# A change to a kernel

A Trainium2 kernel in Tile for eight cores. Each change is traced through the code before it is run; then its result is given, and at the end why.

## The reference

~~~python
import numpy as np
import jax
import jax.numpy as jnp
def _softmax(x, axis=-1):
    return jax.nn.softmax(x, axis=axis)
def _gelu(x):
    return jax.nn.gelu(x, approximate=True)
def _silu(x):
    return jax.nn.silu(x)
def _sigmoid(x):
    return jax.nn.sigmoid(x)
def _layernorm(x, axis=-1, eps=1e-05):
    m = jnp.mean(x, axis=axis, keepdims=True)
    v = jnp.var(x, axis=axis, keepdims=True)
    return (x - m) / jnp.sqrt(v + eps)
def _scatter_add(tgt, idx, src, axis=0):
    return tgt.at[idx].add(src)
def _segment_sum(src, seg, n):
    return jax.ops.segment_sum(src, seg, n)
kernel_name = 'mk_prb_d1_jaxref_r8_6be1d0'
def setup_float32(seed: int=0):
    np.random.seed(seed)
    _w = jnp.asarray
    def _L0_attn_setup():
        import jax, jax.numpy as jnp
        import numpy as np
        import math
        HIDDEN = 128
        HEADS = 16
        HEAD_DIM = HIDDEN // HEADS
        B, S = (2, 256)
        def _xavier(key, shape):
            fan_in, fan_out = (shape[1], shape[0])
            limit = math.sqrt(6.0 / (fan_in + fan_out))
            return jax.random.uniform(key, shape, jnp.float32, -limit, limit)
        key = jax.random.key(0)
        ks = jax.random.split(key, 5)
        x = jax.random.normal(ks[0], (B, S, HIDDEN), jnp.float32)
        Wq = _xavier(ks[1], (HIDDEN, HIDDEN))
        Wk = _xavier(ks[2], (HIDDEN, HIDDEN))
        Wv = _xavier(ks[3], (HIDDEN, HIDDEN))
        Wo = _xavier(ks[4], (HIDDEN, HIDDEN))
        bq = jnp.zeros((HIDDEN,), jnp.float32)
        bk = jnp.zeros((HIDDEN,), jnp.float32)
        bv = jnp.zeros((HIDDEN,), jnp.float32)
        bo = jnp.zeros((HIDDEN,), jnp.float32)
        return {'x': x, 'Wq': Wq, 'bq': bq, 'Wk': Wk, 'bk': bk, 'Wv': Wv, 'bv': bv, 'Wo': Wo, 'bo': bo}
    _L0_attn_in = _L0_attn_setup()
    def _L0_ffn_setup():
        import jax, jax.numpy as jnp
        import numpy as np
        key = jax.random.key(0)
        k1, k2, k3 = jax.random.split(key, 3)
        B, T, D, E = (4, 256, 128, 8)
        x = jax.random.normal(k1, (B, T, D), dtype=jnp.float32)
        gate_w = jax.random.normal(k2, (E, D), dtype=jnp.float32) * (1.0 / np.sqrt(D))
        bound = float(np.sqrt(6.0 / (D + D)))
        We = jax.random.uniform(k3, (E, D, D), dtype=jnp.float32, minval=-bound, maxval=bound)
        return {'x': x, 'gate_w': gate_w, 'We': We}
    _L0_ffn_in = _L0_ffn_setup()
    _d = {'L0_attn_x': _L0_attn_in['x'], 'L0_attn_Wq': _L0_attn_in['Wq'], 'L0_attn_bq': _L0_attn_in['bq'], 'L0_attn_Wk': _L0_attn_in['Wk'], 'L0_attn_bk': _L0_attn_in['bk'], 'L0_attn_Wv': _L0_attn_in['Wv'], 'L0_attn_bv': _L0_attn_in['bv'], 'L0_attn_Wo': _L0_attn_in['Wo'], 'L0_attn_bo': _L0_attn_in['bo'], 'L0_ffn_gate_w': _L0_ffn_in['gate_w'], 'L0_ffn_We': _L0_ffn_in['We']}
    _x0 = _d['L0_attn_x']
    _d['L0_attn_x'] = jax.random.normal(jax.random.fold_in(jax.random.key(0), 1), (32, 256, 128), dtype=_x0.dtype)
    del _x0
    return _d
def reference_float32(L0_attn_x, L0_attn_Wq, L0_attn_bq, L0_attn_Wk, L0_attn_bk, L0_attn_Wv, L0_attn_bv, L0_attn_Wo, L0_attn_bo, L0_ffn_gate_w, L0_ffn_We):
    def _L0_attn_ref(x, Wq, bq, Wk, bk, Wv, bv, Wo, bo):
        import jax, jax.numpy as jnp
        import numpy as np
        import math
        HIDDEN = 128
        HEADS = 16
        HEAD_DIM = HIDDEN // HEADS
        B, S = (2, 256)
        def _xavier(key, shape):
            fan_in, fan_out = (shape[1], shape[0])
            limit = math.sqrt(6.0 / (fan_in + fan_out))
            return jax.random.uniform(key, shape, jnp.float32, -limit, limit)
        b, s, d = x.shape
        h, hd = (HEADS, HEAD_DIM)
        q = (x @ Wq.T + bq).reshape(b, s, h, hd).transpose(0, 2, 1, 3)
        k = (x @ Wk.T + bk).reshape(b, s, h, hd).transpose(0, 2, 1, 3)
        v = (x @ Wv.T + bv).reshape(b, s, h, hd).transpose(0, 2, 1, 3)
        scores = jnp.einsum('bhqd,bhkd->bhqk', q, k) / math.sqrt(hd)
        causal = jnp.tril(jnp.ones((s, s), bool))
        scores = jnp.where(causal, scores, -jnp.inf)
        attn = jax.nn.softmax(scores, axis=-1)
        out = jnp.einsum('bhqk,bhkd->bhqd', attn, v)
        out = out.transpose(0, 2, 1, 3).reshape(b, s, d)
        return out @ Wo.T + bo
    def _L0_ffn_ref(x, gate_w, We):
        import jax, jax.numpy as jnp
        import numpy as np
        top_k = 2
        logits = jnp.einsum('btd,ed->bte', x, gate_w)
        top_val, top_idx = jax.lax.top_k(logits, top_k)
        top_w = jax.nn.softmax(top_val, axis=-1)
        y_all = jnp.einsum('btd,edm->btem', x, We)
        x_experts = jnp.take_along_axis(y_all, top_idx[..., None], axis=2)
        out = jnp.sum(x_experts * top_w[..., None], axis=2)
        return out
    x = L0_attn_x
    xn = _layernorm(x, axis=-1)
    x = x + _L0_attn_ref(xn, L0_attn_Wq, L0_attn_bq, L0_attn_Wk, L0_attn_bk, L0_attn_Wv, L0_attn_bv, L0_attn_Wo, L0_attn_bo) + _L0_ffn_ref(xn, L0_ffn_gate_w, L0_ffn_We)
    return x
_drawn_inputs = setup_float32
def setup_float32(seed=0):
    import zlib
    import numpy as np
    out = dict(_drawn_inputs(seed))
    spreads = {'L0_attn_bq': (0.0, 0.582),
     'L0_attn_bk': (0.0, 0.8),
     'L0_attn_bv': (0.0, 0.1),
     'L0_attn_bo': (0.0, 0.1)}
    factors = {}
    for name, (base, spread) in spreads.items():
        noise = np.random.default_rng([zlib.crc32(name.encode()), seed]).standard_normal(out[name].shape)
        drawn = base * np.exp(spread * noise) if base else spread * noise
        out[name] = jnp.asarray(drawn.astype(out[name].dtype))
    for name, factor in factors.items():
        out[name] = (out[name] * factor).astype(out[name].dtype)
    return out
def setup_inputs():
    return {k: jnp.asarray(v).astype(jnp.bfloat16) for k, v in setup_float32(0).items()}
def reference(**inputs):
    out = reference_float32(**{k: v.astype(jnp.float32) for k, v in inputs.items()})
    return jax.tree.map(lambda v: v.astype(jnp.bfloat16), out)
~~~

## The kernel

This version passes the check below.

~~~python
import numpy as np
import ml_dtypes
from concourse import mybir
import concourse.bass as bass
from concourse.libnrt import (
    PhysicalAddress,
    get_dma_mask_from_physical,
    logical_to_physical_core_id,
)
BF = mybir.dt.bfloat16
F32 = mybir.dt.float32
AF = mybir.ActivationFunctionType
OP = mybir.AluOpType
AX = mybir.AxisListType
NEG = -1e30
def input_shard_spec():
    return {"L0_attn_x": (("core_a", "core_b", "hbm"), None, None)}
def bc(ap, axis, n):
    ap = ap.unsqueeze(axis)
    shape = list(ap.shape)
    shape[axis] = n
    return ap.to_broadcast(shape)
def constants():
    p = np.arange(128)
    ident = np.eye(128)
    r = p % 32
    col = np.arange(128)
    maskl = (r[:, None] == (col % 32)[None, :]).astype(np.float64)
    nat = 2 * (r % 16) + r // 16
    maskr = np.where(nat[:, None] > nat[None, 0:32], NEG, 0.0)
    kmask = ((p[:, None] % 32) // 8 == np.arange(128)[None, :] // 32).astype(np.float64)
    vmask = (p[:, None] // 32 == np.arange(4)[None, :]).astype(np.float64)
    selbo = np.zeros((128, 128))
    selbo[8, :] = 1.0
    ones = np.ones((128, 128))
    parts = dict(ident=ident, maskl=maskl, maskr=maskr, kmask=kmask,
                 vmask=vmask, selbo=selbo, ones=ones)
    off, o = {}, 0
    for k, v in parts.items():
        off[k] = (o, o + v.shape[1])
        o += v.shape[1]
    blob = np.concatenate(list(parts.values()), axis=1).astype(ml_dtypes.bfloat16)
    return blob, off
CHUNKS = [[0, 4], [1, 3], [2, 5, 6, 7]]
PIECES = {0: [(0, 128)], 1: [(32, 32), (64, 64)], 2: [(64, 64)], 3: [(96, 32)]}
def kernel(tc, ins, outs):
    nc = tc.nc
    x = ins["L0_attn_x"]
    out = outs[0]
    blob, off = constants()
    blob_d = nc.inline_tensor(blob.view(np.uint8), name="cblob").bitcast(BF)
    NB = blob.shape[1]
    scale = float(1.0 / np.sqrt(8.0))
    nc.scalar.preload_act_table_set("natural_log_exp_and_others")
    wscr = nc.dram_tensor("wscr", [64, 128], BF)
    with tc.sbuf_pool(name="sb", bufs=1) as sb, tc.sbuf_pool(name="eb", bufs=6) as eb, \
            tc.psum_pool(name="ps", bufs=1) as ps:
        def T(shape, dt, name):
            return sb.tile(shape, dt, name=name)
        xt = T([128, 4, 2, 128], BF, "xt")
        cb = T([128, NB], BF, "cb")
        rows = T([9, 128], BF, "rows")
        w4 = T([128, 4, 128], BF, "w4")
        we = T([128, 8, 128], BF, "we")
        C = {k: cb[:, a:b] for k, (a, b) in off.items()}
        bcol = T([128, 4], BF, "bcol")
        def xload(b0, b1):
            nc.sync.dma_start(out=xt[:, b0:b1].rearrange("p b t d -> p b (t d)"),
                              in_=x[b0:b1].rearrange("b (p t) d -> p b (t d)", t=2))
        def wload(i, n):
            nc.sync.dma_start(out=w4[:, i], in_=ins["L0_attn_" + n][:, :])
        for i, n in enumerate(["bq", "bk"]):
            nc.gpsimd.dma_start(out=bcol[:, i:i + 1], in_=ins["L0_attn_" + n][:].unsqueeze(1))
        xload(0, 1)
        nc.sync.dma_start(out=cb[:], in_=blob_d[:, :])
        wload(1, "Wk")
        wload(0, "Wq")
        xload(1, 4)
        wload(2, "Wv")
        nc.sync.dma_start(out=rows[0:8, :], in_=ins["L0_ffn_gate_w"][:, :])
        wload(3, "Wo")
        nc.sync.dma_start(out=we[:], in_=ins["L0_ffn_We"][:, :, :].rearrange("e d m -> d e m"))
        nc.gpsimd.dma_start(out=bcol[:, 2:3], in_=ins["L0_attn_bv"][:].unsqueeze(1))
        nc.gpsimd.dma_start(out=rows[8:9, :], in_=ins["L0_attn_bo"][:].unsqueeze(0))
        SA = ps.tile([128, 3, 512], F32, name="SA")
        SB = ps.tile([128, 2, 512], F32, name="SB")
        AV = ps.tile([128, 2, 4, 4, 9], F32, name="AV")
        MI = ps.tile([128, 512], F32, name="MI")
        FV = ps.tile([128, 512], F32, name="FV")
        MIb = MI[:].bitcast(BF).rearrange("p (a b) -> p a b", b=128)
        FVb = FV[:].bitcast(BF).rearrange("p (a b) -> p a b", b=128)
        SBb = SB[:].rearrange("p a b -> p (a b)").bitcast(BF).rearrange("p (a b) -> p a b", b=128)
        stats = T([128, 8, 6], F32, "stats")
        mv = T([128, 8, 2], F32, "mv")
        lnv = T([128, 8], F32, "lnv")
        rstd = T([128, 8], F32, "rstd")
        epsc = T([128, 1], F32, "epsc")
        xn = T([128, 8, 128], BF, "xn")
        xT = T([128, 8, 128], BF, "xT")
        xnT = T([128, 4, 8, 2, 16], BF, "xnT")
        wT = T([128, 4, 128], BF, "wT")
        gT = T([128, 8], BF, "gT")
        gc = T([128, 8], F32, "gc")
        ghl = T([128, 16], BF, "ghl")
        bT = T([128, 4], F32, "bT")
        bqs = T([128, 1], F32, "bqs")
        bvb = T([128, 128], BF, "bvb")
        QT = T([128, 4, 256], BF, "QT")
        KT = T([128, 4, 8, 32], BF, "KT")
        Kz = T([128, 4, 8, 128], BF, "Kz")
        Vc = T([128, 4, 32, 9], BF, "Vc")
        Vx = T([128, 4, 32, 4, 9], BF, "Vx")
        vm = T([128, 4], F32, "vm")
        at = T([128, 4, 2, 128], BF, "at")
        attnT = T([128, 4, 256], BF, "attnT")
        rec = T([128, 4, 2, 16], F32, "rec")
        xc = T([128, 4, 256], F32, "xc")
        cbc = T([128, 128], F32, "cbc")
        wbt = T([128, 8, 8, 128], BF, "wbt")
        xs = T([128, 8, 8, 128], BF, "xs")
        yo = T([128, 4, 256], BF, "yo")
        recv = T([128, 8, 4, 256], BF, "recv")
        mm = nc.tensor.matmul
        def ln_stats(b):
            for t in range(2):
                nc.vector.bn_stats(stats[:, 2 * b + t], xt[:, b, t])
            for t in range(2):
                nc.vector.bn_aggr(mv[:, 2 * b + t], stats[:, 2 * b + t])
        def ln_rstd(b0, b1):
            s = slice(2 * b0, 2 * b1)
            nc.scalar.activation(lnv[:, s], mv[:, s, 1], AF.Ln, bias=epsc[:], scale=1.0)
            nc.scalar.activation(rstd[:, s], lnv[:, s], AF.Exp, scale=-0.5)
        def ln_xn(b):
            for i in (2 * b, 2 * b + 1):
                nc.vector.tensor_scalar(xn[:, i], xt[:, b, i % 2], mv[:, i, 0:1], rstd[:, i:i + 1],
                                        OP.subtract, OP.mult)
        def xTrans(b0, b1):
            n = 2 * (b1 - b0)
            for i in range(n):
                nc.tensor.transpose(FVb[:, i], xt[:, b0 + i // 2, i % 2], C["ident"])
            nc.scalar.activation(xT[:, 2 * b0:2 * b1], FVb[:, 0:n], AF.Copy)
        def xnTrans(b):
            for t in range(2):
                nc.tensor.transpose(MIb[:, t], xn[:, 2 * b + t], C["ident"])
            nc.vector.tensor_copy(xnT[:, b].rearrange("d k t p -> d t k p"),
                                  MIb[:, 0:2].rearrange("d t (k p) -> d t k p", p=16))
        def wtr(i, j):
            for k in range(i, j):
                nc.tensor.transpose(SBb[:, k], w4[:, k], C["ident"])
        def wev(i, j, eng=None):
            if eng is None:
                nc.scalar.activation(wT[:, i:j], SBb[:, i:j], AF.Copy)
            else:
                eng.tensor_copy(wT[:, i:j], SBb[:, i:j])
        def wotr():
            nc.tensor.transpose(FVb[:, 0], w4[:, 3], C["ident"])
            nc.vector.tensor_copy(wT[:, 3], FVb[:, 0])
        def bias():
            nc.vector.tensor_copy(bT[:, 0:2], bcol[:, 0:2])
            nc.vector.tensor_scalar(bqs[:], bT[:, 0:1], scale, None, OP.mult)
        def wgate():
            nc.tensor.transpose(FVb[:, 7, 0:8], rows[0:8, :], C["ident"][0:8, 0:8])
            nc.vector.tensor_copy(gT[:], FVb[:, 7, 0:8])
            mm(FV[:, 472:480], lhsT=C["ones"], rhs=gT[:], start=True, stop=True, skip_group_check=True)
            nc.vector.scalar_tensor_tensor(gc[:], FV[:, 472:480], -1.0 / 128.0, gT[:], OP.mult, OP.add)
            nc.vector.tensor_copy(ghl[:, 0:8], gc[:])
            nc.vector.tensor_tensor(ghl[:, 8:16], gc[:], ghl[:, 0:8], OP.subtract)
        def qk(b, split=False):
            r = xnT[:, b].rearrange("d k t p -> d (k t p)")
            mm(MI[:, 256:512], lhsT=wT[:, 1], rhs=r, start=True, stop=True)
            mm(MI[:, 0:256], lhsT=wT[:, 0], rhs=r, start=True, stop=True)
            nc.vector.tensor_scalar(KT[:, b].rearrange("d k p -> d (k p)"), MI[:, 256:512],
                                    bT[:, 1:2], None, OP.add)
            nc.scalar.activation(QT[:, b], MI[:, 0:256], AF.Identity, bias=bqs[:], scale=scale)
            kz = Kz[:, b].rearrange("p k (j c) -> p k j c", j=4)
            km = C["kmask"].rearrange("p (j c) -> p j c", j=4)
            for ks in ([slice(0, 8, 4), slice(1, 4), slice(5, 8)] if split else [slice(0, 8)]):
                n = len(range(8)[ks])
                nc.vector.tensor_tensor(kz[:, ks], bc(KT[:, b, ks], 2, 4), bc(km, 1, n), OP.mult)
        def vproj(b):
            wv = wT[:, 2].rearrange("d (s j e) -> d j s e", s=4, j=4)
            for kb in range(8):
                l = xnT[:, b, kb].rearrange("d t p -> d (t p)")
                for j in range(4):
                    mm(MI[32 * j:32 * j + 32, 32 * kb:32 * kb + 32], lhsT=l, rhs=wv[:, j],
                       start=(kb == 0), stop=(kb == 7), skip_group_check=True)
            nc.vector.tensor_copy(Vc[:, b, :, 0:8], MI[:, 0:256].rearrange("p (a e) -> p a e", e=8))
            for j in range(4):
                eng = nc.vector if (b == 0 and j < 2) else nc.gpsimd
                eng.tensor_scalar(Vx[:, b, :, j], Vc[:, b], vm[:, j:j + 1], 1.0, OP.mult, OP.mult)
        def gates_mm():
            for i in range(8):
                for h in range(2):
                    mm(FV[:, 384 + 8 * i:392 + 8 * i], lhsT=xT[:, i], rhs=ghl[:, 8 * h:8 * h + 8],
                       start=(i == 0 and h == 0), stop=(h == 1), skip_group_check=True)
        def gates():
            V = nc.vector
            z = FV[:, 384:448].rearrange("p (a e) -> p a e", e=8)
            top = T([128, 8, 8], F32, "top")
            dz = T([128, 8, 8], F32, "dz")
            sel = T([128, 8, 8], F32, "sel")
            ez = T([128, 8, 8], F32, "ez")
            sm = T([128, 8], F32, "sm")
            rs = T([128, 8], F32, "rs")
            wb = T([128, 8, 8], BF, "wb")
            for i in range(8):
                V.max(top[:, i], z[:, i])
            V.tensor_tensor(dz[:], z, bc(top[:, :, 0], 2, 8), OP.subtract)
            V.tensor_tensor(sel[:], z, bc(top[:, :, 1], 2, 8), OP.is_ge)
            V.tensor_tensor(dz[:], dz[:], bc(rstd[:], 2, 8), OP.mult)
            nc.scalar.activation(ez[:], dz[:], AF.Exp)
            V.tensor_tensor(ez[:], ez[:], sel[:], OP.mult)
            V.tensor_reduce(sm[:], ez[:], AX.X, OP.add)
            V.reciprocal(rs[:], sm[:])
            V.tensor_tensor(wb[:], ez[:], bc(rs[:], 2, 8), OP.mult)
            self_wb.append(wb)
        self_wb = []
        def wtrans():
            wb = self_wb[0]
            V = nc.vector
            nc.tensor.transpose(FVb[0:64, 6], wb[:].rearrange("p a e -> p (a e)"), C["ident"])
            wts = T([64, 128], BF, "wts")
            V.tensor_copy(wts[:], FVb[0:64, 6])
            nc.sync.dma_start(out=wscr[:, :], in_=wts[:])
            for h in range(4):
                nc.sync.dma_start(
                    out=wbt[:, 2 * h:2 * h + 2].rearrange("p a e q -> p (a e q)"),
                    in_=wscr[16 * h:16 * h + 16, :].rearrange("a q -> (a q)").partition_broadcast(128))
        def xscale(b):
            for i in (2 * b, 2 * b + 1):
                eng = nc.vector if i % 4 != 3 else nc.gpsimd
                eng.tensor_tensor(xs[:, i].rearrange("d e (k p) -> d e k p", p=16),
                                        bc(xnT[:, i // 2, :, i % 2], 1, 8),
                                        wbt[:, i].rearrange("d e (k p) -> d e k p", p=16), OP.mult)
        def resid():
            nc.vector.tensor_copy(bvb[:], bcol[:, 2:3].to_broadcast([128, 128]))
            mm(FV[:, 256:384], lhsT=bvb[:], rhs=wT[:, 3], start=True, stop=False)
            mm(FV[:, 256:384], lhsT=C["selbo"][0:9, :], rhs=rows[:], start=False, stop=True)
            nc.vector.tensor_copy(cbc[:], FV[:, 256:384])
            for b in range(4):
                nc.gpsimd.tensor_tensor(xc[:, b].rearrange("p (t d) -> p t d", t=2), xt[:, b],
                                        bc(cbc[:], 1, 2), OP.add)
        def fill_mm(g, chunks):
            st = (SA, SB)[g % 2]
            m = len(chunks)
            os_ = [0] * m
            depth = max(len(CHUNKS[c]) for (_, c, _) in chunks)
            for n in range(depth):
                for i, (b, c, s) in enumerate(chunks):
                    if n >= len(CHUNKS[c]):
                        continue
                    kb = CHUNKS[c][n]
                    W = 256 - 32 * kb
                    R = slice(32 * s, 32 * s + 32)
                    mm(st[:, i, os_[i]:os_[i] + W], lhsT=Kz[R, b, kb], rhs=QT[R, b, 32 * kb:256],
                       start=(n == 0), stop=False, skip_group_check=True)
                for i, (b, c, s) in enumerate(chunks):
                    if n >= len(CHUNKS[c]):
                        continue
                    R = slice(32 * s, 32 * s + 32)
                    mm(st[:, i, os_[i]:os_[i] + 32], lhsT=C["maskl"][R, :], rhs=C["maskr"][R, :],
                       start=False, stop=True, skip_group_check=True)
                    os_[i] += 256 - 32 * CHUNKS[c][n]
            return None
        def fill_exp(g, chunks, es):
            st = (SA, SB)[g % 2]
            m = len(chunks)
            es[g] = eb.tile([128, 3, 384], BF, name="e")
            nc.scalar.activation(es[g][:, 0:m], st[:, 0:m, 0:384], AF.Exp)
        def av(chunk, ei):
            b, c, s = chunk
            o = 0
            for kb in CHUNKS[c]:
                for qb in range(kb, 8):
                    p0 = 32 * (qb % 4)
                    q = o + 32 * (qb - kb)
                    mm(AV[p0:p0 + 32, qb // 4, s], lhsT=ei[:, q:q + 32], rhs=Vx[:, b, 4 * kb + s],
                       start=(s == 0 and kb == 0 and qb < 4), stop=False, skip_group_check=True)
                o += 256 - 32 * kb
        def norm(b):
            a = AV[:].rearrange("p t s j e -> p t (s j) e")
            nc.vector.reciprocal(rec[:, b], a[:, :, :, 8])
            for t in range(2):
                nc.vector.tensor_tensor(at[:, b, t].rearrange("p (h e) -> p h e", e=8), a[:, t, :, 0:8],
                                        bc(rec[:, b, t], 2, 8), OP.mult)
        def attnt(b):
            for t in range(2):
                nc.tensor.transpose(MIb[:, t], at[:, b, t], C["ident"])
            nc.vector.tensor_copy(attnT[:, b].rearrange("d (t k p) -> d k t p", t=2, p=16),
                                  MIb[:, 0:2].rearrange("d a (k t p) -> d (a k) t p", t=2, p=16))
        def ffn(b, ts=(0, 1)):
            for t in ts:
                i = 2 * b + t
                o = FV[:, 256 + 128 * t:384 + 128 * t]
                for e in range(8):
                    mm(o, lhsT=xs[:, i, e], rhs=we[:, e], start=(t == 0 and e == 0), stop=False,
                       skip_group_check=True)
        def wo(b):
            for t in range(2):
                o = FV[:, 256 + 128 * t:384 + 128 * t]
                mm(o, lhsT=attnT[:, b, 128 * t:128 * t + 128], rhs=wT[:, 3],
                   start=False, stop=True, skip_group_check=True)
            nc.vector.tensor_tensor(yo[:, b], FV[:, 256:512], xc[:, b], OP.add)
        stream = [(b, c, s) for b in range(4) for c in range(3) for s in range(4)]
        fills, i = [], 0
        while i < 48:
            m = 3 if len(fills) % 2 == 0 else 2
            fills.append(stream[i:i + m])
            i += m
        es = {}
        hold = []
        left = [12] * 4
        done = []
        def flush():
            while hold:
                ch, ei = hold[0]
                if ch[0] > 0 and left[ch[0] - 1] == 0 and (ch[0] - 1) not in done:
                    return
                hold.pop(0)
                av(ch, ei)
                left[ch[0]] -= 1
        def finish_norm():
            for b in range(4):
                if left[b] == 0 and b not in done:
                    norm(b)
                    done.append(b)
        BG = {
            0: [lambda: xnTrans(1), gates_mm, lambda: ln_xn(2), lambda: ln_xn(3)],
            1: [lambda: qk(1)],
            2: [gates],
            3: [lambda: vproj(1), wotr],
            4: [lambda: xnTrans(2), resid],
            5: [lambda: qk(2), wtrans],
            7: [lambda: vproj(2), lambda: attnt(0)],
            9: [lambda: xnTrans(3), lambda: xscale(0)],
            10: [lambda: qk(3), lambda: xscale(1)],
            11: [lambda: ffn(0, (0,))],
            12: [lambda: vproj(3), lambda: ffn(0, (1,)), lambda: xscale(2)],
            13: [lambda: attnt(1), lambda: wo(0), lambda: xscale(3)],
            14: [lambda: ffn(1, (0,))],
            15: [lambda: ffn(1, (1,)), lambda: wo(1)],
            16: [lambda: ffn(2, (0,))],
            17: [lambda: attnt(2), lambda: ffn(2, (1,)), lambda: wo(2)],
            18: [lambda: ffn(3)],
        }
        with tc.collective(replica_groups=[list(range(8))], shared_outs=[recv[:]], sems=4) as cc:
            with tc.manual_schedule(engines={mybir.EngineType.PE, mybir.EngineType.Activation}):
                nc.vector.memset(epsc[:], 1e-5)
                nc.gpsimd.memset(Vc[:, :, :, 8:9], 1.0)
                ln_stats(0)
                ln_rstd(0, 1)
                ln_xn(0)
                xTrans(0, 1)
                wtr(0, 2)
                wev(0, 2)
                bias()
                xnTrans(0)
                qk(0, True)
                xTrans(1, 4)
                ln_stats(1)
                wtr(2, 3)
                wev(2, 3, nc.vector)
                fill_mm(0, fills[0])
                ln_rstd(1, 2)
                ln_xn(1)
                wgate()
                nc.vector.tensor_copy(vm[:], C["vmask"])
                vproj(0)
                for g, ch in enumerate(fills):
                    fill_exp(g, ch, es)
                    if g == 0:
                        ln_stats(2)
                        ln_stats(3)
                        ln_rstd(2, 4)
                    if g + 1 < len(fills):
                        fill_mm(g + 1, fills[g + 1])
                    finish_norm()
                    if g > 0:
                        hold.extend((c, es[g - 1][:, i]) for i, c in enumerate(fills[g - 1]))
                        if g >= 3:
                            flush()
                    for fn in BG.get(g, []):
                        fn()
                hold.extend((c, es[len(fills) - 1][:, i]) for i, c in enumerate(fills[-1]))
                flush()
                finish_norm()
                attnt(3)
                wo(3)
            ov = out[:, :, :].rearrange("(r b) (p t) d -> p r b (t d)", b=4, t=2)
            for arm in tc.SwitchCoreId([mybir.EngineType.Pool, mybir.EngineType.SP], n=256):
                rank = arm.logical % 8
                me = logical_to_physical_core_id(arm.logical, arm.node_id_4)
                base = arm.logical - rank
                root = logical_to_physical_core_id(base, arm.node_id_4)
                pa = PhysicalAddress.from_phys(root, node_id=arm.node_id_4)
                if rank == 0:
                    masks = [get_dma_mask_from_physical(
                        logical_to_physical_core_id(base + r, arm.node_id_4), root) for r in range(1, 8)]
                    total = sum(bin(m).count("1") for m in masks)
                    cc.wait_entry_barrier(synchronizes=[recv[:]])
                    for b in range(4):
                        nc.sync.dma_start(out=ov[:, 0, b], in_=yo[:, b])
                        cc.wait_inc(cc.sems[b], total, acquire=[recv[:, 1:8, b]])
                        nc.sync.dma_start(out=ov[:, 1:8, b], in_=recv[:, 1:8, b])
                else:
                    mask = get_dma_mask_from_physical(me, root)
                    for b in range(4):
                        cc.remote_dma(recv[:, rank, b], yo[:, b], remote_sem=cc.sems[b], pid=pa.pnc,
                                      routing_id=pa.rid, dma_engine_mask=mask)
~~~

## The check

Each version is built for the chip and then run in the instruction-level simulator with its race detector on. The run must end, and the outputs must be finite and agree with the reference within bounds. A version can fail by a data race, a semaphore race, a deadlock, NaN or inf, wrong values, a read of memory that it has not written, or a refusal by the build. The simulator fills memory that was never written with NaN and refuses most reads of bytes that still belong to an earlier tile. Tile gives a tile its slot at its first write; tiles of one tag take their slots in the order in which the code first writes them, while other ready work may be reordered; a deadlock over slots is found when the kernel is built.

## Change 1, to the kernel above

~~~diff
--- before.py
+++ after.py
@@ -69,19 +69,20 @@
                               in_=x[b0:b1].rearrange("b (p t) d -> p b (t d)", t=2))
         def wload(i, n):
             nc.sync.dma_start(out=w4[:, i], in_=ins["L0_attn_" + n][:, :])
-        for i, n in enumerate(["bq", "bk"]):
-            nc.gpsimd.dma_start(out=bcol[:, i:i + 1], in_=ins["L0_attn_" + n][:].unsqueeze(1))
-        xload(0, 1)
-        nc.sync.dma_start(out=cb[:], in_=blob_d[:, :])
-        wload(1, "Wk")
-        wload(0, "Wq")
-        xload(1, 4)
-        wload(2, "Wv")
-        nc.sync.dma_start(out=rows[0:8, :], in_=ins["L0_ffn_gate_w"][:, :])
-        wload(3, "Wo")
-        nc.sync.dma_start(out=we[:], in_=ins["L0_ffn_We"][:, :, :].rearrange("e d m -> d e m"))
-        nc.gpsimd.dma_start(out=bcol[:, 2:3], in_=ins["L0_attn_bv"][:].unsqueeze(1))
-        nc.gpsimd.dma_start(out=rows[8:9, :], in_=ins["L0_attn_bo"][:].unsqueeze(0))
+        def loads():
+            for i, n in enumerate(["bq", "bk"]):
+                nc.gpsimd.dma_start(out=bcol[:, i:i + 1], in_=ins["L0_attn_" + n][:].unsqueeze(1))
+            xload(0, 1)
+            nc.sync.dma_start(out=cb[:], in_=blob_d[:, :])
+            wload(1, "Wk")
+            wload(0, "Wq")
+            xload(1, 4)
+            wload(2, "Wv")
+            nc.sync.dma_start(out=rows[0:8, :], in_=ins["L0_ffn_gate_w"][:, :])
+            wload(3, "Wo")
+            nc.sync.dma_start(out=we[:], in_=ins["L0_ffn_We"][:, :, :].rearrange("e d m -> d e m"))
+            nc.gpsimd.dma_start(out=bcol[:, 2:3], in_=ins["L0_attn_bv"][:].unsqueeze(1))
+            nc.gpsimd.dma_start(out=rows[8:9, :], in_=ins["L0_attn_bo"][:].unsqueeze(0))
         SA = ps.tile([128, 3, 512], F32, name="SA")
         SB = ps.tile([128, 2, 512], F32, name="SB")
         AV = ps.tile([128, 2, 4, 4, 9], F32, name="AV")
@@ -94,6 +95,7 @@
         mv = T([128, 8, 2], F32, "mv")
         lnv = T([128, 8], F32, "lnv")
         rstd = T([128, 8], F32, "rstd")
+        nm = T([128, 8], F32, "nm")
         epsc = T([128, 1], F32, "epsc")
         xn = T([128, 8, 128], BF, "xn")
         xT = T([128, 8, 128], BF, "xT")
@@ -121,11 +123,14 @@
         yo = T([128, 4, 256], BF, "yo")
         recv = T([128, 8, 4, 256], BF, "recv")
         mm = nc.tensor.matmul
-        def ln_stats(b):
-            for t in range(2):
-                nc.vector.bn_stats(stats[:, 2 * b + t], xt[:, b, t])
-            for t in range(2):
-                nc.vector.bn_aggr(mv[:, 2 * b + t], stats[:, 2 * b + t])
+        def ln_bn(*bs):
+            for b in bs:
+                for t in range(2):
+                    nc.vector.bn_stats(stats[:, 2 * b + t], xt[:, b, t])
+        def ln_aggr(*bs):
+            for b in bs:
+                for t in range(2):
+                    nc.vector.bn_aggr(mv[:, 2 * b + t], stats[:, 2 * b + t])
         def ln_rstd(b0, b1):
             s = slice(2 * b0, 2 * b1)
             nc.scalar.activation(lnv[:, s], mv[:, s, 1], AF.Ln, bias=epsc[:], scale=1.0)
@@ -134,14 +139,21 @@
             for i in (2 * b, 2 * b + 1):
                 nc.vector.tensor_scalar(xn[:, i], xt[:, b, i % 2], mv[:, i, 0:1], rstd[:, i:i + 1],
                                         OP.subtract, OP.mult)
-        def xTrans(b0, b1):
-            n = 2 * (b1 - b0)
-            for i in range(n):
+        def ln_xn_pool(b0, b1):
+            sl = slice(2 * b0, 2 * b1)
+            nc.gpsimd.tensor_scalar(nm[:, sl], mv[:, sl, 0], -1.0, 0.0, OP.mult, OP.add)
+            for i in range(2 * b0, 2 * b1):
+                nc.gpsimd.tensor_scalar(xn[:, i], xt[:, i // 2, i % 2], nm[:, i:i + 1], rstd[:, i:i + 1],
+                                        OP.add, OP.mult)
+        def x_t(b0, b1):
+            for i in range(2 * (b1 - b0)):
                 nc.tensor.transpose(FVb[:, i], xt[:, b0 + i // 2, i % 2], C["ident"])
-            nc.scalar.activation(xT[:, 2 * b0:2 * b1], FVb[:, 0:n], AF.Copy)
-        def xnTrans(b):
+        def x_ev(b0, b1):
+            nc.scalar.activation(xT[:, 2 * b0:2 * b1], FVb[:, 0:2 * (b1 - b0)], AF.Copy)
+        def xn_t(b):
             for t in range(2):
                 nc.tensor.transpose(MIb[:, t], xn[:, 2 * b + t], C["ident"])
+        def xn_ev(b):
             nc.vector.tensor_copy(xnT[:, b].rearrange("d k t p -> d t k p"),
                                   MIb[:, 0:2].rearrange("d t (k p) -> d t k p", p=16))
         def wtr(i, j):
@@ -152,94 +164,105 @@
                 nc.scalar.activation(wT[:, i:j], SBb[:, i:j], AF.Copy)
             else:
                 eng.tensor_copy(wT[:, i:j], SBb[:, i:j])
-        def wotr():
+        def wo_t():
             nc.tensor.transpose(FVb[:, 0], w4[:, 3], C["ident"])
+        def wo_ev():
             nc.vector.tensor_copy(wT[:, 3], FVb[:, 0])
         def bias():
             nc.vector.tensor_copy(bT[:, 0:2], bcol[:, 0:2])
             nc.vector.tensor_scalar(bqs[:], bT[:, 0:1], scale, None, OP.mult)
-        def wgate():
+        def wgate_t():
             nc.tensor.transpose(FVb[:, 7, 0:8], rows[0:8, :], C["ident"][0:8, 0:8])
+        def wgate_c():
             nc.vector.tensor_copy(gT[:], FVb[:, 7, 0:8])
+        def wgate_m():
             mm(FV[:, 472:480], lhsT=C["ones"], rhs=gT[:], start=True, stop=True, skip_group_check=True)
-            nc.vector.scalar_tensor_tensor(gc[:], FV[:, 472:480], -1.0 / 128.0, gT[:], OP.mult, OP.add)
-            nc.vector.tensor_copy(ghl[:, 0:8], gc[:])
-            nc.vector.tensor_tensor(ghl[:, 8:16], gc[:], ghl[:, 0:8], OP.subtract)
-        def qk(b, split=False):
+        GD = [
+            lambda: nc.vector.scalar_tensor_tensor(gc[:], FV[:, 472:480], -1.0 / 128.0, gT[:], OP.mult, OP.add),
+            lambda: nc.vector.tensor_copy(ghl[:, 0:8], gc[:]),
+            lambda: nc.vector.tensor_tensor(ghl[:, 8:16], gc[:], ghl[:, 0:8], OP.subtract),
+        ]
+        def qk_mm(b):
             r = xnT[:, b].rearrange("d k t p -> d (k t p)")
             mm(MI[:, 256:512], lhsT=wT[:, 1], rhs=r, start=True, stop=True)
             mm(MI[:, 0:256], lhsT=wT[:, 0], rhs=r, start=True, stop=True)
+        def k_ev(b):
             nc.vector.tensor_scalar(KT[:, b].rearrange("d k p -> d (k p)"), MI[:, 256:512],
                                     bT[:, 1:2], None, OP.add)
+        def q_ev(b):
             nc.scalar.activation(QT[:, b], MI[:, 0:256], AF.Identity, bias=bqs[:], scale=scale)
-            kz = Kz[:, b].rearrange("p k (j c) -> p k j c", j=4)
+        def kz(b, ks):
+            o = Kz[:, b].rearrange("p k (j c) -> p k j c", j=4)
             km = C["kmask"].rearrange("p (j c) -> p j c", j=4)
-            for ks in ([slice(0, 8, 4), slice(1, 4), slice(5, 8)] if split else [slice(0, 8)]):
-                n = len(range(8)[ks])
-                nc.vector.tensor_tensor(kz[:, ks], bc(KT[:, b, ks], 2, 4), bc(km, 1, n), OP.mult)
-        def vproj(b):
+            n = len(range(8)[ks])
+            nc.vector.tensor_tensor(o[:, ks], bc(KT[:, b, ks], 2, 4), bc(km, 1, n), OP.mult)
+        def v_mm(b):
             wv = wT[:, 2].rearrange("d (s j e) -> d j s e", s=4, j=4)
             for kb in range(8):
                 l = xnT[:, b, kb].rearrange("d t p -> d (t p)")
                 for j in range(4):
                     mm(MI[32 * j:32 * j + 32, 32 * kb:32 * kb + 32], lhsT=l, rhs=wv[:, j],
                        start=(kb == 0), stop=(kb == 7), skip_group_check=True)
+        def v_ev(b):
             nc.vector.tensor_copy(Vc[:, b, :, 0:8], MI[:, 0:256].rearrange("p (a e) -> p a e", e=8))
+        def v_x(b, nd):
             for j in range(4):
-                eng = nc.vector if (b == 0 and j < 2) else nc.gpsimd
+                eng = nc.vector if j < nd else nc.gpsimd
                 eng.tensor_scalar(Vx[:, b, :, j], Vc[:, b], vm[:, j:j + 1], 1.0, OP.mult, OP.mult)
         def gates_mm():
             for i in range(8):
                 for h in range(2):
                     mm(FV[:, 384 + 8 * i:392 + 8 * i], lhsT=xT[:, i], rhs=ghl[:, 8 * h:8 * h + 8],
                        start=(i == 0 and h == 0), stop=(h == 1), skip_group_check=True)
-        def gates():
-            V = nc.vector
-            z = FV[:, 384:448].rearrange("p (a e) -> p a e", e=8)
-            top = T([128, 8, 8], F32, "top")
-            dz = T([128, 8, 8], F32, "dz")
-            sel = T([128, 8, 8], F32, "sel")
-            ez = T([128, 8, 8], F32, "ez")
-            sm = T([128, 8], F32, "sm")
-            rs = T([128, 8], F32, "rs")
-            wb = T([128, 8, 8], BF, "wb")
+        z = FV[:, 384:448].rearrange("p (a e) -> p a e", e=8)
+        top = T([128, 8, 8], F32, "top")
+        dz = T([128, 8, 8], F32, "dz")
+        sel = T([128, 8, 8], F32, "sel")
+        ez = T([128, 8, 8], F32, "ez")
+        sm = T([128, 8], F32, "sm")
+        rs = T([128, 8], F32, "rs")
+        wb = T([128, 8, 8], BF, "wb")
+        wts = T([64, 128], BF, "wts")
+        V = nc.vector
+        def g_max():
             for i in range(8):
                 V.max(top[:, i], z[:, i])
-            V.tensor_tensor(dz[:], z, bc(top[:, :, 0], 2, 8), OP.subtract)
-            V.tensor_tensor(sel[:], z, bc(top[:, :, 1], 2, 8), OP.is_ge)
-            V.tensor_tensor(dz[:], dz[:], bc(rstd[:], 2, 8), OP.mult)
+        G1 = [
+            lambda: V.tensor_tensor(dz[:], z, bc(top[:, :, 0], 2, 8), OP.subtract),
+            lambda: V.tensor_tensor(sel[:], z, bc(top[:, :, 1], 2, 8), OP.is_ge),
+            lambda: V.tensor_tensor(dz[:], dz[:], bc(rstd[:], 2, 8), OP.mult),
+        ]
+        def g_exp():
             nc.scalar.activation(ez[:], dz[:], AF.Exp)
-            V.tensor_tensor(ez[:], ez[:], sel[:], OP.mult)
-            V.tensor_reduce(sm[:], ez[:], AX.X, OP.add)
-            V.reciprocal(rs[:], sm[:])
-            V.tensor_tensor(wb[:], ez[:], bc(rs[:], 2, 8), OP.mult)
-            self_wb.append(wb)
-        self_wb = []
+        G2 = [
+            lambda: V.tensor_tensor(ez[:], ez[:], sel[:], OP.mult),
+            lambda: V.tensor_reduce(sm[:], ez[:], AX.X, OP.add),
+            lambda: V.reciprocal(rs[:], sm[:]),
+            lambda: V.tensor_tensor(wb[:], ez[:], bc(rs[:], 2, 8), OP.mult),
+        ]
         def wtrans():
-            wb = self_wb[0]
-            V = nc.vector
             nc.tensor.transpose(FVb[0:64, 6], wb[:].rearrange("p a e -> p (a e)"), C["ident"])
-            wts = T([64, 128], BF, "wts")
+        def wtrans_ev():
             V.tensor_copy(wts[:], FVb[0:64, 6])
             nc.sync.dma_start(out=wscr[:, :], in_=wts[:])
             for h in range(4):
                 nc.sync.dma_start(
                     out=wbt[:, 2 * h:2 * h + 2].rearrange("p a e q -> p (a e q)"),
                     in_=wscr[16 * h:16 * h + 16, :].rearrange("a q -> (a q)").partition_broadcast(128))
-        def xscale(b):
-            for i in (2 * b, 2 * b + 1):
-                eng = nc.vector if i % 4 != 3 else nc.gpsimd
-                eng.tensor_tensor(xs[:, i].rearrange("d e (k p) -> d e k p", p=16),
-                                        bc(xnT[:, i // 2, :, i % 2], 1, 8),
-                                        wbt[:, i].rearrange("d e (k p) -> d e k p", p=16), OP.mult)
+        def xscale(i, eng=None):
+            (eng or nc.vector).tensor_tensor(xs[:, i].rearrange("d e (k p) -> d e k p", p=16),
+                                             bc(xnT[:, i // 2, :, i % 2], 1, 8),
+                                             wbt[:, i].rearrange("d e (k p) -> d e k p", p=16), OP.mult)
         def resid():
-            nc.vector.tensor_copy(bvb[:], bcol[:, 2:3].to_broadcast([128, 128]))
             mm(FV[:, 256:384], lhsT=bvb[:], rhs=wT[:, 3], start=True, stop=False)
             mm(FV[:, 256:384], lhsT=C["selbo"][0:9, :], rhs=rows[:], start=False, stop=True)
+        def bvb_():
+            nc.vector.tensor_copy(bvb[:], bcol[:, 2:3].to_broadcast([128, 128]))
+        def cbc_ev():
             nc.vector.tensor_copy(cbc[:], FV[:, 256:384])
-            for b in range(4):
-                nc.gpsimd.tensor_tensor(xc[:, b].rearrange("p (t d) -> p t d", t=2), xt[:, b],
-                                        bc(cbc[:], 1, 2), OP.add)
+        def resid_x(b):
+            nc.gpsimd.tensor_tensor(xc[:, b].rearrange("p (t d) -> p t d", t=2), xt[:, b],
+                                    bc(cbc[:], 1, 2), OP.add)
         def fill_mm(g, chunks):
             st = (SA, SB)[g % 2]
             m = len(chunks)
@@ -286,6 +309,7 @@
         def attnt(b):
             for t in range(2):
                 nc.tensor.transpose(MIb[:, t], at[:, b, t], C["ident"])
+        def attn_ev(b):
             nc.vector.tensor_copy(attnT[:, b].rearrange("d (t k p) -> d k t p", t=2, p=16),
                                   MIb[:, 0:2].rearrange("d a (k t p) -> d (a k) t p", t=2, p=16))
         def ffn(b, ts=(0, 1)):
@@ -300,6 +324,7 @@
                 o = FV[:, 256 + 128 * t:384 + 128 * t]
                 mm(o, lhsT=attnT[:, b, 128 * t:128 * t + 128], rhs=wT[:, 3],
                    start=False, stop=True, skip_group_check=True)
+        def yo_ev(b):
             nc.vector.tensor_tensor(yo[:, b], FV[:, 256:512], xc[:, b], OP.add)
         stream = [(b, c, s) for b in range(4) for c in range(3) for s in range(4)]
         fills, i = [], 0
@@ -310,82 +335,97 @@
         es = {}
         hold = []
         left = [12] * 4
-        done = []
-        def flush():
+        def both(*fns):
+            return list(fns)
+        L = lambda f, *a: (lambda: f(*a))
+        A8 = slice(0, 8)
+        BG = {
+            0: [L(v_mm, 0), L(xn_t, 1), L(ln_bn, 3), L(v_ev, 0), GD[0], L(ln_aggr, 2), GD[1], L(ln_aggr, 3), GD[2],
+                L(xn_ev, 1), L(v_x, 0, 2), L(ln_rstd, 2, 4)],
+            1: [L(gates_mm), L(qk_mm, 1), L(ln_xn_pool, 2, 4), L(g_max), L(k_ev, 1), L(q_ev, 1)] + G1[:2] +
+               [L(kz, 1, A8), G1[2]],
+            2: [L(g_exp), L(v_mm, 1)],
+            3: [G2[0], L(wo_t), L(v_ev, 1), L(v_x, 1, 0), G2[1], L(wo_ev), G2[2], L(bvb_), G2[3]],
+            4: [L(wtrans), L(resid), L(xn_t, 2), L(wtrans_ev), L(xn_ev, 2), L(cbc_ev), L(resid_x, 0)],
+            5: [L(qk_mm, 2), L(k_ev, 2), L(q_ev, 2), L(kz, 2, A8)],
+            6: [L(norm, 0)],
+            7: [L(v_mm, 2), L(v_ev, 2), L(v_x, 2, 0), L(resid_x, 1)],
+            8: [L(attnt, 0), L(attn_ev, 0)],
+            9: [L(xn_t, 3), L(xn_ev, 3), L(xscale, 0)],
+            10: [L(qk_mm, 3), L(k_ev, 3), L(q_ev, 3), L(kz, 3, A8), L(xscale, 1), L(resid_x, 2)],
+            11: [L(ffn, 0, (0,)), L(norm, 1), L(xscale, 2), L(xscale, 3, nc.gpsimd)],
+            12: [L(v_mm, 3), L(ffn, 0, (1,)), L(wo, 0), L(v_ev, 3), L(v_x, 3, 2), L(yo_ev, 0)],
+            13: [L(attnt, 1), L(attn_ev, 1), L(ffn, 1, (0,)), L(xscale, 4)],
+            14: [L(ffn, 1, (1,)), L(wo, 1), L(xscale, 5), L(yo_ev, 1), L(resid_x, 3), L(xscale, 7, nc.gpsimd)],
+            15: [L(ffn, 2, (0,)), L(xscale, 6)],
+            16: [L(norm, 2), L(ffn, 2, (1,))],
+            17: [L(attnt, 2), L(attn_ev, 2), L(wo, 2), L(yo_ev, 2)],
+            18: [L(ffn, 3, (0,)), L(ffn, 3, (1,))],
+        }
+        norm_at = {6: 0, 11: 1, 16: 2}
+        def flush(normed):
             while hold:
                 ch, ei = hold[0]
-                if ch[0] > 0 and left[ch[0] - 1] == 0 and (ch[0] - 1) not in done:
+                if ch[0] > 0 and left[ch[0] - 1] == 0 and (ch[0] - 1) not in normed:
                     return
                 hold.pop(0)
                 av(ch, ei)
                 left[ch[0]] -= 1
-        def finish_norm():
-            for b in range(4):
-                if left[b] == 0 and b not in done:
-                    norm(b)
-                    done.append(b)
-        BG = {
-            0: [lambda: xnTrans(1), gates_mm, lambda: ln_xn(2), lambda: ln_xn(3)],
-            1: [lambda: qk(1)],
-            2: [gates],
-            3: [lambda: vproj(1), wotr],
-            4: [lambda: xnTrans(2), resid],
-            5: [lambda: qk(2), wtrans],
-            7: [lambda: vproj(2), lambda: attnt(0)],
-            9: [lambda: xnTrans(3), lambda: xscale(0)],
-            10: [lambda: qk(3), lambda: xscale(1)],
-            11: [lambda: ffn(0, (0,))],
-            12: [lambda: vproj(3), lambda: ffn(0, (1,)), lambda: xscale(2)],
-            13: [lambda: attnt(1), lambda: wo(0), lambda: xscale(3)],
-            14: [lambda: ffn(1, (0,))],
-            15: [lambda: ffn(1, (1,)), lambda: wo(1)],
-            16: [lambda: ffn(2, (0,))],
-            17: [lambda: attnt(2), lambda: ffn(2, (1,)), lambda: wo(2)],
-            18: [lambda: ffn(3)],
-        }
-        with tc.collective(replica_groups=[list(range(8))], shared_outs=[recv[:]], sems=4) as cc:
-            with tc.manual_schedule(engines={mybir.EngineType.PE, mybir.EngineType.Activation}):
-                nc.vector.memset(epsc[:], 1e-5)
-                nc.gpsimd.memset(Vc[:, :, :, 8:9], 1.0)
-                ln_stats(0)
-                ln_rstd(0, 1)
-                ln_xn(0)
-                xTrans(0, 1)
-                wtr(0, 2)
-                wev(0, 2)
-                bias()
-                xnTrans(0)
-                qk(0, True)
-                xTrans(1, 4)
-                ln_stats(1)
-                wtr(2, 3)
-                wev(2, 3, nc.vector)
-                fill_mm(0, fills[0])
-                ln_rstd(1, 2)
-                ln_xn(1)
-                wgate()
-                nc.vector.tensor_copy(vm[:], C["vmask"])
-                vproj(0)
-                for g, ch in enumerate(fills):
-                    fill_exp(g, ch, es)
-                    if g == 0:
-                        ln_stats(2)
-                        ln_stats(3)
-                        ln_rstd(2, 4)
-                    if g + 1 < len(fills):
-                        fill_mm(g + 1, fills[g + 1])
-                    finish_norm()
-                    if g > 0:
-                        hold.extend((c, es[g - 1][:, i]) for i, c in enumerate(fills[g - 1]))
-                        if g >= 3:
-                            flush()
-                    for fn in BG.get(g, []):
-                        fn()
-                hold.extend((c, es[len(fills) - 1][:, i]) for i, c in enumerate(fills[-1]))
-                flush()
-                finish_norm()
-                attnt(3)
-                wo(3)
+        with tc.manual_schedule():
+            loads()
+            nc.gpsimd.memset(epsc[:], 1e-5)
+            nc.gpsimd.memset(Vc[:, :, :, 8:9], 1.0)
+            nc.gpsimd.tensor_copy(vm[:], C["vmask"])
+            outer = tc.collective(replica_groups=[list(range(8))], shared_outs=[recv[:]], sems=4)
+            cc = outer.__enter__()
+            ln_bn(0)
+            ln_aggr(0)
+            ln_rstd(0, 1)
+            bias()
+            x_t(0, 1)
+            x_ev(0, 1)
+            wtr(0, 2)
+            wev(0, 2)
+            ln_xn(0)
+            xn_t(0)
+            xn_ev(0)
+            qk_mm(0)
+            wgate_t()
+            x_t(1, 4)
+            ln_bn(1)
+            k_ev(0)
+            q_ev(0)
+            ln_aggr(1)
+            kz(0, slice(0, 8, 4))
+            ln_rstd(1, 2)
+            wtr(2, 3)
+            fill_mm(0, fills[0])
+            kz(0, slice(1, 4))
+            x_ev(1, 4)
+            wgate_c()
+            kz(0, slice(5, 8))
+            wgate_m()
+            wev(2, 3, nc.vector)
+            ln_bn(2)
+            ln_xn(1)
+            for g, ch in enumerate(fills):
+                fill_exp(g, ch, es)
+                if g + 1 < len(fills):
+                    fill_mm(g + 1, fills[g + 1])
+                if g > 0:
+                    hold.extend((c, es[g - 1][:, i]) for i, c in enumerate(fills[g - 1]))
+                if g >= 2:
+                    flush([b for gg, b in norm_at.items() if gg < g])
+                for fn in BG.get(g, []):
+                    fn()
+            hold.extend((c, es[len(fills) - 1][:, i]) for i, c in enumerate(fills[-1]))
+            flush([0, 1, 2])
+            norm(3)
+            attnt(3)
+            attn_ev(3)
+            wo(3)
+            yo_ev(3)
+        if True:
             ov = out[:, :, :].rearrange("(r b) (p t) d -> p r b (t d)", b=4, t=2)
             for arm in tc.SwitchCoreId([mybir.EngineType.Pool, mybir.EngineType.SP], n=256):
                 rank = arm.logical % 8
@@ -407,3 +447,4 @@
                     for b in range(4):
                         cc.remote_dma(recv[:, rank, b], yo[:, b], remote_sem=cc.sems[b], pid=pa.pnc,
                                       routing_id=pa.rid, dma_engine_mask=mask)
+        outer.__exit__(None, None, None)
~~~

### Trace

1. Hunks in order.
 - The loads move into `loads()`; same tiles and queues.
 - New tile `nm` [128, 8] F32, 32 bytes per partition.
 - `ln_stats` splits into `ln_bn` (`stats`) and `ln_aggr` (`mv`).
 - `ln_xn_pool` is added (writes `nm`, `xn` on GpSimd).
 - `xTrans`, `xnTrans`, `wotr`, `wgate`, `qk`, `vproj`, `wtrans`, `resid`, `attnt` and `wo` are cut into a PE part and an evacuation part, banks FV and MI; `gates` is cut into `g_max`, `G1`, `g_exp` and `G2`.
 - The gate tiles `top` to `wts` are made at the outer level.
 - `xscale` takes a tile index and an engine.
 - `BG` becomes a finer list; `norm` gets fixed places, and `flush` takes the normed batches.
 - `manual_schedule()` has no engine set and encloses the loads; the collective is entered by hand and left after the switch.

2. Loads and early reads. `loads()` is called first under `manual_schedule()`, before any reader. `vm` is now written by `nc.gpsimd.tensor_copy(vm[:], C["vmask"])`, SBUF to SBUF, after the `cb` load in the code; its first reader is `v_x(0, 2)` at g=0. `epsc` is set before `ln_rstd(0, 1)`. These close.

3. `nm` and the GpSimd normalisation. `nm[:, sl] = mv[:, sl, 0] * -1 + 0`, then `xn = (xt + nm) * rstd`, the same value as subtracting the mean. At g=0 the list holds `ln_aggr 2`, `ln_aggr 3` and `ln_rstd 2, 4`; `ln_bn(2)` is in the prologue and `ln_bn(3)` in g=0. `ln_xn_pool(2, 4)` comes at g=1. All its operands are in SBUF, so the Trainium skill's ban on GpSimd touching PSUM is respected. Closed by the g=0 list.

4. Prologue, bank FV. `wgate_t` writes `FVb[:, 7, 0:8]`, bytes 1792 to 1807. `x_t(1, 4)` writes `FVb` 0 to 5, bytes 0 to 1535. `x_ev(1, 4)` and `wgate_c` read them, then `wgate_m` writes fp32 columns 472 to 479, bytes 1888 to 1919. A later `first_mm` clears bits and leaves data, as the Trainium skill states on its PSUM page. `GD[0]` reads 472:480 at g=0 before `gates_mm` at g=1. Closed by disjoint bytes.

5. Prologue, bank MI. `xn_t(0)` then `xn_ev(0)`; `qk_mm(0)` then `k_ev(0)` and `q_ev(0)`. Each evacuation stands before the next writer of the same bytes. SB: `wtr(2, 3)` writes `SBb[:, 2]`, read by `wev(2, 3, nc.vector)` before `fill_mm(1)` at g=0 writes SB. Closed.

6. g=0, bank MI. The list begins `L(v_mm, 0), L(xn_t, 1), L(ln_bn, 3), L(v_ev, 0)`. Does the transpose of batch 1 hit the projection of V before it is copied out?
 - `v_mm(0)` writes `MI[32 * j:32 * j + 32, 32 * kb:32 * kb + 32]` for kb 0 to 7 and j 0 to 3: fp32 columns 0 to 255, bytes 0 to 1023, on all 128 partitions.
 - `xn_t(1)` writes `MIb[:, t]` for t = 0, 1. `MIb` is MI bitcast to BF in blocks of 128, so block 0 is bytes 0 to 255 and block 1 is 256 to 511. Those are fp32 columns 0 to 127.
 - `v_ev(0)` reads `MI[:, 0:256]`, bytes 0 to 1023, after both in program order.
 Tracked dependencies follow the order of the calls: `v_ev` is a reader after the last writer, `xn_t(1)`. So for kb 0 to 3 it copies pairs of bf16 `xn` values taken as fp32; for kb 4 to 7 it copies V.

7. Could anything rescue step 6? The before code had `vproj(0)` with its copy complete, then `xnTrans(1)` at g=0. The new list has no `v_ev` between the two PE writers, and MI is one tile with one address. `xn_ev(1)` later reads the transposes, still intact, so only V of batch 0 is spoilt. The high half of each fp32 word is a finite bf16 from `xn`, so the word is finite and of order one: no NaN. The accesses carry dependencies through the same tile, so no race either.

8. Effect. `Vc[:, 0, 0:16, 0:8]` holds wrong numbers; `v_x(0, 2)` spreads them to `Vx[:, 0, 0:16]`. `av` for batch 0 uses `Vx[:, b, 4 * kb + s]` with kb 0 to 3, keys that every query attends to, and the early queries attend to nothing else. The denominator column 8 is still 1.0. `at`, `attnT` and `yo` of batch 0 are wrong on every core, one batch in four, by order-one amounts in attention that go through Wo.

9. Other MI intervals. g=1: `qk_mm(1)`, `k_ev`, `q_ev`. g=2: `v_mm(1)`, with `v_ev(1)` at g=3 before `xn_t(2)` at g=4. g=12: `v_mm(3)` and `v_ev(3)` before `attnt(1)` at g=13. Only g=0 interleaves.

10. FV later. g=3: `wo_t` to `FVb` 0, then `wo_ev`. g=4: `wtrans` to bytes 1536 to 1791 and `resid` to columns 256 to 383 (bytes 1024 to 1535), read separately. The FFN group of batch 0 ends at `yo_ev(0)` in g=12, before `ffn(1, (0,))` at g=13 with its `start`. `yo_ev(1)` at g=14 precedes `ffn(2, (0,))` at g=15, and `yo_ev(2)` at g=17 precedes batch 3 at g=18. Closed.

11. AV and slots. Fill 4 holds two chunks of batch 0 and one of batch 1; it joins `hold` at g=5, `norm(0)` is at g=6, and batch 1 is released at g=7, with es 4 to 7 live out of 6 slots. Fill 9 joins at g=10, `norm(1)` at 11. Fill 14 joins at g=15, `norm(2)` at 16, released at 17. With 19 fills, g=18 is the last, then `norm(3)`. Every slot's old readers precede its reuse in the code: no cycle is seen.

12. Scaled inputs and the tail. `xscale` 2 and 3 at g=11 precede `ffn(1)` at 13 and 14; 4 at 13, 5 and 6 at 14 and 15, 7 at 14, each before its reader. `resid_x(3)` at g=14 precedes `yo_ev(3)`.

13. The collective is entered inside `manual_schedule` and left after it. How the builder treats that nesting is not in the printed lines; no fault is claimed.

14. The one fault found is step 6, certain on every schedule that keeps call-order dependencies: the first half of batch 0's V is overwritten before `v_ev(0)`. The result is finite, ordered and wrong, so a mismatch with the reference is forecast.

Verdict before the run: it gives wrong values (chance of passing: 3 in 100).

### Result

The version gave wrong values.

~~~text
AssertionError: relative error 1.301487e-01 > 2e-2
assert 0.13014874414033267 < 0.02
~~~

## Trying a fix

Step 6 found the fault: `L(xn_t, 1)` stands between `L(v_mm, 0)` and `L(v_ev, 0)` and overwrites MI columns 0 to 127. The message's relative error 0.130 against the bound 0.02 is this spoilt V of batch 0. The transpose must follow `v_ev(0)`.

~~~diff
--- before.py
+++ after.py
@@ -341,5 +341,5 @@
         A8 = slice(0, 8)
         BG = {
-            0: [L(v_mm, 0), L(xn_t, 1), L(ln_bn, 3), L(v_ev, 0), GD[0], L(ln_aggr, 2), GD[1], L(ln_aggr, 3), GD[2],
+            0: [L(v_mm, 0), L(ln_bn, 3), L(v_ev, 0), L(xn_t, 1), GD[0], L(ln_aggr, 2), GD[1], L(ln_aggr, 3), GD[2],
                 L(xn_ev, 1), L(v_x, 0, 2), L(ln_rstd, 2, 4)],
             1: [L(gates_mm), L(qk_mm, 1), L(ln_xn_pool, 2, 4), L(g_max), L(k_ev, 1), L(q_ev, 1)] + G1[:2] +
~~~

`v_ev(0)` now reads MI columns 0 to 255 straight after their only writer, and `xn_t(1)` waits for that read. The Vector order is unchanged, no tile is added, and `xn_ev(1)` still follows its transposes. The later MI, FV and AV intervals and the six `e` slots were recounted without another overwrite. The remaining risk is a race or small numeric fault that the wrong values hid. Chance of passing: 93 in 100.

The patched version passed the check.

The pass confirms that moving `L(xn_t, 1)` behind `L(v_ev, 0)` removes the wrong values; the patched version was not run on a chip. The patch cures the fault. It gives up the transposes of batch 1 running before the copy of V, and later PE calls queue behind that wait. The code shows another place: `AV` is idle at g=0 and could hold the projection.

## Why change 1 failed

The deciding rule is that a read gets the last write made before it in call order. Tile's dependencies enforce that order between the engines, and the PE queue keeps its two writers in order, so no race is reported. Before the change `vproj(0)` held both the matmuls and the copy, so no other writer of MI could stand between them. A chip would be harmed too: the Trainium skill's PSUM page says a PE transpose of 2-byte elements never accumulates and overwrites.

The trace in hindsight. Step 6 decided it, with step 7 excluding a rescue and step 8 following the finite values to the output. One phrase of step 8 is false: not every query attends to all keys of kb 0 to 3, since under the causal mask a query in the first half attends only to those not later than itself; every query still meets some of the spoilt keys, so the conclusion stands. The failing message gives one overall error and does not show that only batch 0 was wrong, but the patched version moves only the transpose of batch 1 behind that copy and passes, which fits the claim. The pass also shows that the slots of step 11 and the hand-entered collective left open in step 13 hold in this check. Call-order dependencies, assumed in steps 6 and 14, fit both results.

To carry over. When a helper that fills a PSUM tile and empties it is split into two calls, list for each bank the writers between the fill and its copy, in bytes through every bitcast view.
